# A change to a kernel

A Trainium2 kernel in raw Bass. Each change is traced through the code before it is run; then its result is given, and at the end why.

## The inputs

From the reference program:

~~~python
kernel_name = 'mk_conv_attn_hybrid_d2_conv_nhwc128_8b78d5'
~~~

The reference program's inputs, by name, type and shape:

~~~text
x: float32 [4, 32, 128, 128]
L0_conv_key_w: float32 [1, 16, 16, 9, 2]
L0_conv_key_skip_w: float32 [1, 16]
L0_conv_key_skip_b: float32 [16]
L0_conv_query_w: float32 [1, 16, 16, 9, 2]
L0_conv_query_skip_w: float32 [1, 16]
L0_conv_query_skip_b: float32 [16]
L0_conv_value_w: float32 [1, 16, 16, 9, 2]
L0_conv_value_skip_w: float32 [1, 16]
L0_conv_value_skip_b: float32 [16]
L0_conv_proj_w: float32 [16, 1, 32, 17, 2]
L0_conv_proj_skip_w: float32 [16, 1]
L0_conv_proj_skip_b: float32 [1]
L0_conv_norm1_g: float32 [1]
L0_conv_norm1_b: float32 [1]
L0_conv_attn_norm_g: float32 [1]
L0_conv_attn_norm_b: float32 [1]
L0_conv_norm2_g: float32 [1]
L0_conv_norm2_b: float32 [1]
L0_conv_mixer_w1: float32 [1, 1, 32, 17, 2]
L0_conv_mixer_skip_w1: float32 [1, 1]
L0_conv_mixer_skip_b1: float32 [1]
L0_conv_mixer_norm_g1: float32 [1]
L0_conv_mixer_norm_b1: float32 [1]
L0_conv_mixer_w2: float32 [1, 1, 32, 17, 2]
L0_conv_mixer_skip_w2: float32 [1, 1]
L0_conv_mixer_skip_b2: float32 [1]
L0_conv_mixer_norm_g2: float32 [1]
L0_conv_mixer_norm_b2: float32 [1]
L0_conv_mixer_out_g: float32 [1]
L0_conv_mixer_out_b: float32 [1]
L1_attn_rotation_params: float32 [16384]
L1_attn_entangle_params: float32 [16384]
L1_attn_Wq: float32 [128, 128]
L1_attn_Wk: float32 [128, 128]
L1_attn_Wv: float32 [128, 128]
L1_ffn_router_w: float32 [128, 8]
L1_ffn_router_b: float32 [8]
L1_ffn_expert_w: float32 [8, 128, 128]
L1_ffn_expert_b: float32 [8, 128]
~~~

## The kernel

This version passes the check below. Parts that the changes do not touch are left out, as marked.

~~~python
from contextlib import ExitStack
import numpy as np
import concourse.bass as bass
from concourse import mybir
F32 = mybir.dt.float32
F32R = mybir.dt.float32r
F16 = mybir.dt.float16
ALU = mybir.AluOpType
ACT = mybir.ActivationFunctionType
AX = mybir.AxisListType
P = 128
NB, NT, NH, NW = 4, 32, 128, 128
NI = NB * NT
# ... lines 14 to 17 left out
FM = 2 * K17
ROWS = 2 * K17
NM = ROWS * K17
MT = [(m, min(P, NM - m)) for m in range(0, NM, P)]
LOWT = 4
HC = 34
# ... lines 24 to 29 stand in the diff
SEQ = NT * NH
KT = SEQ // P
QC = 512
NQC = SEQ // QC
EXPERTS = 8
# ... lines 35 to 39 left out
def tables():
# ... lines 41 to 45 left out
    idft = np.zeros((P, P))
# ... lines 47 to 49 left out
    batch = np.kron(np.eye(NB), np.ones((NT, NT))) / NT
    low = np.zeros((ROWS, K17))
# ... lines 52 to 54 left out
    low[0, 0] = 1
    lowm = np.zeros(P * len(MT))
    lowm[:NM] = 64 * low.ravel()
    var = np.zeros((2, K17, 2, K17))
# ... lines 59 to 64 left out
    house = np.eye(P) - 2.0 / (axis @ axis) * np.outer(axis, axis)
    house[:, P - 1] = 0.0
    pick = np.zeros((P, 2))
# ... lines 68 to 75 stand in the diff
        at += a.shape[1]
    return np.concatenate([a for _, a in parts], 1).astype(np.float32), where
class Names(dict):
# ... lines 79 to 82 left out
class Chain:
    def __init__(self, eng, sem):
        self.eng, self.sem, self.n, self.off = eng, sem, 0, 0
    def step(self, ins):
        ins.then_inc(self.sem, 1)
        self.n += 1
        self.eng.wait_ge(self.sem, self.off + self.n)
    def enter(self, it, per):
        self.before, self.per = self.n, per
        self.off = it * per
    def leave(self, count):
        assert self.n - self.before == self.per, (self.n - self.before, self.per)
        self.n = self.before + self.per * count
        self.off = 0
def reached(eng, sem, value):
    if not (isinstance(value, int) and value <= 0):
        eng.wait_ge(sem, value)
def over(ap, axis, n):
    shape = list(ap.shape)
    return ap.unsqueeze(axis).to_broadcast(shape[:axis] + [n] + shape[axis:])
def semaphores(nc, held, stage, names):
    made = {n: nc.alloc_semaphore(f"{stage}_{n}") for n in names.split()}
    held.extend(made.values())
    return Names(made)
def memory(nc, ctx, where):
    m = Views()
    def sb(scope, name, shape, dtype=F32):
        return scope.enter_context(nc.sbuf_tensor(name, shape, dtype))
    m.b = sb(ctx, "images_b", [P, NI, NW])
    keep = sb(ctx, "keep", [P, where['pick'][1]])
    m.keep = keep
    m.ident = keep[:, 0:P]
# ... lines 115 to 118 left out
    m.sc = small[:, 0:len(SCALARS)]
    m.skips = small[:, 32:96]
    m.biases = small[:, 96:144]
    m.col = small[:, 144:176]
    m.gram = small[:, 176:208]
    m.pair = [ctx.enter_context(nc.psum_tensor(f"banks_{i}", [P, 1024], F32))[:, :] for i in range(4)]
    m.ps = [m.pair[i // 2][:, i % 2 * 512:i % 2 * 512 + 512] for i in range(8)]
# ... lines 126 to 128 left out
    with ExitStack() as l0:
        m.a = sb(l0, "images_a", [P, NI, NW])
        c0 = where['dft'][0]
        m.tab = sb(l0, "table", [P, where['var'][1] - c0])
        def tab(name, rows=P):
# ... lines 134 to 136 left out
        m.dft17 = m.dft.rearrange("p (s k) -> p s k", s=2)[:, :, 0:K17]
        m.rows, m.cols, m.batch, m.low, m.var = tab('rows', FM), tab('cols', FM), tab('batch'), tab('low'), tab('var')
# ... lines 139 to 142 left out
        m.coef = pair[:, 1, :].rearrange("p (x y) -> p x y", x=FM)
        mixw = sb(l0, "mixer_weights", [P, 2 * NM])
        m.mixw = mixw[:, :].rearrange("p (r k c) -> p r k c", r=ROWS, c=2)
        f = sb(l0, "features", [P, FQ * FQ])
        m.ft = f[:, :].rearrange("p (x y) -> p x y", x=FQ)
        m.half17 = f[:, 0:P * FM].rearrange("p (t x) -> p t x", t=P)
# ... lines 149 to 155 stand in the diff
        m.modesT = r[:, 0:1280].rearrange("p (k c t) -> p k c t", k=5, c=2)
# ... lines 157 to 168 stand in the diff
    m.probT = b[:, 8448:10496].rearrange("p (h t) -> p h t", h=HEADS)
    m.probD = b[:, 0:2048].rearrange("p (h t) -> p h t", h=HEADS)
    m.mixD = b[:, 2048:2176]
    m.mixT = b[:, 2176:2304]
# ... lines 173 to 189 left out
        m.wt = sb(l1, "weights", [P, 2, QW])
        m.wH = sb(l1, "weights_high", [P, DEEP, QW], F16)
        m.wL = sb(l1, "weights_low", [P, DEEP, QW], F16)
        m.oS = sb(l1, "sums", [P, QW])
# ... lines 194 to 218 left out
        m.root = sb(l1, "roots", [P, 8])
    with ExitStack() as l2:
# ... lines 221 to 237 left out
        m.fac = sb(l2, "row_factors", [P, 4, NI])
        m.g1 = sb(l2, "gate_sums", [P, 2, NI])
        m.logit, m.ex, m.cnt, m.win = (t[:, :, :, :].rearrange("p a b c -> p (a b c)").rearrange("p (t e) -> p t e", e=EXPERTS)
# ... lines 241 to 247 stand in the diff
    with nc.Block() as block:
        @block.sync
        def _(sp):
            for q in range(4):
                sp.dma_start(m.a[:, q * Q:q * Q + Q, :], x[:, q * Q:q * Q + Q, :]).then_inc(s.x, 16)
            sp.wait_ge(s.ready, 1)
            for q in range(4):
                sp.dma_start(tok[:, q * Q:q * Q + Q, :], m.a[:, q * Q:q * Q + Q, :]).then_inc(s.stored, 16)
            sp.wait_ge(s.stored, 64)
        @block.gpsimd
        def _(pool):
# ... lines 259 to 268 stand in the diff
                    src = ins[n]
                    if len(src.shape) == 2:
                        src = src.rearrange("a b -> (a b)")
                    act.dma_start(m.sc[:, i:i + 1], src.partition_broadcast(P)).then_inc(s.scalars, 16)
                for i, n in enumerate(['query', 'key', 'value', 'proj']):
                    w = ins[f'L0_conv_{n}_skip_w'].rearrange("a b -> (a b)")
                    act.dma_start(m.skips[:, 16 * i:16 * i + 16], w.partition_broadcast(P)).then_inc(s.scalars, 16)
                    if n == 'proj':
                        w = ins['L0_conv_proj_w'][:, 0]
                        act.dma_start(m.wraw[48:64, 0:16], w[:, 0:16]).then_inc(s.weights, 16)
                        act.dma_start(m.wraw[48:64, K17 + 1:ROWS], w[:, 31:15:-1]).then_inc(s.weights, 16)
# ... lines 280 to 283 left out
                    act.dma_start(m.wraw[16 * i:16 * i + 16, 0:8, 0:9], w[:, 0:8]).then_inc(s.weights, 16)
                    act.dma_start(m.wraw[16 * i:16 * i + 16, K17 + 1:K17 + 9, 0:9], w[:, 15:7:-1])\
                        .then_inc(s.weights, 16)
                load_mixer(act, m, ins, 1, s.weights)
            act.wait_ge(s.added, 1)
# ... lines 289 to 300 stand in the diff
            pe.matmul(m.ps[1][:, 0:32], m.batch, m.spare[:, 352:384], start=True, stop=True).then_inc(s.averaged, 1)
        @block.vector
        def _(vec):
            c = Chain(vec, s.v)
            gs = m.spare[:, 0:192].rearrange("p (g k) -> p g k", g=32)
            two, mean, var, rstd, work = (m.spare[:, 192 + 32 * i:224 + 32 * i] for i in (0, 1, 5, 4, 6))
# ... lines 307 to 358 left out
def stage_forward(nc, held, m, tok):
    s = semaphores(nc, held, "forward", "in0 in1 in2 in3 first copied second scaled v")
    arrived = [s.in0, s.in1, s.in2, s.in3]
# ... lines 362 to 416 left out
    cc, cs, sc, ss = (f[:, a, 0:K17, b, 0:K17] for a in (0, 1) for b in (0, 1))
# ... lines 418 to 421 left out
    c.step(vec.scalar_tensor_tensor(out=im[:, 0:K17], in0=sc, scalar=-1.0, in1=cs, op0=ALU.mult, op1=ALU.subtract))
def stage_modes(nc, held, m):
    s = semaphores(nc, held, "modes", "v modes weights high turned copied gram")
# ... lines 425 to 515 left out
    s = semaphores(nc, held, "weights", "v")
# ... lines 517 to 569 left out
    w.r1, w.mix = m.wk[:, 640:656], m.wk[:, 656:688]
    w.r2, w.r3, w.one = m.wk[:, 720:736], m.wk[:, 800:816], m.wk[:, 880:912]
    return w
def stage_scores(nc, held, m):
    s = semaphores(nc, held, "scores", "v a p0 p1 p2 p3 used done sub exp cleared probs turned copied mixed mixc")
    w = weight_views(m)
    ready = [s.p0, s.p1, s.p2, s.p3]
    left = [(w.ar, 0), (w.ai, 1), (w.ar, 1), (w.an, 0)]
    with nc.Block() as block:
# ... lines 579 to 629 left out
        def _(act):
            for k in range(LOWT):
                if k:
                    act.wait_ge(s.used, 4 * (k - 1) + 4)
                a, part = left[3]
# ... lines 635 to 644 left out
        def _(pe):
# ... lines 646 to 659 left out
            for h in range(HEADS):
                mm = pe.transpose(m.ps[1 + h // 4][:, (h % 4) * P:(h % 4) * P + P], m.probD[:, h, :], m.ident)
                if h % 4 == 3:
                    mm.then_inc(s.turned, 1)
# ... lines 664 to 672 stand in the diff
    a = m.a[:, :, :].rearrange("p a b -> p (a b)")
    with nc.Block() as block:
        @block.tensor
        def _(pe):
            def body(it):
                for u in range(4):
                    i = it * 4 + u
                    reached(pe, s.added, i - 3)
                    pe.matmul(m.ps[u][:, :], m.mixA, a[:, bass.ds(i * 512, 512)], start=True, stop=True)\
                        .then_inc(s.mixed, 1)
# ... lines 683 to 685 left out
            for i, (k, q) in enumerate(steps):
                m0, n = MT[k]
                if i < 2:
                    pe.wait_ge(s.added, NCH)
                reached(pe, s.used, i - 2)
                for part in (0, 1):
                    mm = pe.matmul(m.ps[2 * (i % 3) + part][0:n, :], m.modes[:, part, m0:m0 + n],
                                   m.probT[:, 4 * q:4 * q + 4, :], start=True, stop=True)
                mm.then_inc(s.xm, 1)
# ... lines 695 to 714 stand in the diff
            for q in range(4):
                sp.dma_start(mix[:, 32 * q:32 * q + 32, :], m.a[:, 32 * q:32 * q + 32, :]).then_inc(s.stored, 16)
            sp.wait_ge(s.stored, 64)
        @block.vector
        def _(vec):
# ... lines 720 to 726 left out
            for i, (k, q) in enumerate(steps):
# ... lines 728 to 730 left out
                for j, (part, u) in enumerate([(0, w.ur), (1, w.ui), (0, w.ui), (1, w.ur)]):
                    src = m.ps[2 * (i % 3) + part][0:n, :].rearrange("p (h t) -> p h t", h=4)
                    ins = vec.tensor_tensor(m.zprod[0:n, i % 2, j], src, over(u[0:n, k, 4 * q:4 * q + 4], 2, P), ALU.mult)
                ins.then_inc(s.used, 1)
                if q == 3:
                    vec.wait_ge(s.summed, i + 1)
                    for part in (0, 1):
                        ins = vec.tensor_reduce(m.modesT[0:n, k, part, :], m.zsum[0:n, part].rearrange("p h t -> p t h"),
# ... lines 739 to 749 stand in the diff
                n = MT[k][1]
                pool.wait_ge(s.used, i + 1)
                if q == 0:
                    reached(pool, s.reduced, k)
                pool.tensor_tensor(m.zsum[0:n, 0, 4 * q:4 * q + 4], m.zprod[0:n, i % 2, 0], m.zprod[0:n, i % 2, 1], ALU.subtract)
                pool.tensor_tensor(m.zsum[0:n, 1, 4 * q:4 * q + 4], m.zprod[0:n, i % 2, 2], m.zprod[0:n, i % 2, 3], ALU.add)\
                    .then_inc(s.summed, 1)
def form_coefficients(vec, m, re, im):
    g = m.coef.rearrange("p (a x) (b y) -> p a x b y", a=2, b=2)
    re, im = (v.rearrange("p (r k) -> p r k", r=ROWS) for v in (re, im))
    rp, rn, ip, im_ = re[:, 0:K17], re[:, K17:ROWS], im[:, 0:K17], im[:, K17:ROWS]
    vec.tensor_tensor(g[:, 0, :, 0], rp, rn, ALU.add)
    vec.tensor_tensor(g[:, 1, :, 1], rn, rp, ALU.subtract)
# ... lines 763 to 781 stand in the diff
    with eng.Fori(1, NG // UN) as it:
        for u in range(UN):
            step(it * UN + u, u)
    for u in range(lag):
        step(NG + u, u)
def live(g):
    return not isinstance(g, int) or 0 <= g < NG
def group(images, g):
# ... lines 790 to 911 stand in the diff
    ones, total, mean, var = m.spare[:, 0:P], half[:, 0:128], half[:, 128:256], half[:, 256:384]
    root, root2, t = half[:, 384:512], half[:, 512:640], half[:, 640:768]
    dev = half[:, 768:1024].rearrange("p (t k) -> p t k", k=2)
    sc1, bi1, sc2, bi2, sa, sb = (m.aff[:, i, :] for i in range(6))
    def scalar(i):
        return m.sc[:, i:i + 1]
    with nc.Block() as block:
        @block.tensor
        def _(pe):
            pe.wait_ge(s.ones, 1)
            for i, src in enumerate([total, t]):
                pe.wait_ge(s.sums, i + 1)
                pe.matmul(m.ps[i][:, 0:P], ones, src, start=True, stop=True).then_inc(s.summed, 1)
        @block.scalar
        def _(act):
            for i, (dst, src) in enumerate([(root, var), (root2, t)][:2 if kind == 'proj' else 1]):
                act.wait_ge(s.added, i + 1)
                act.activation(dst, src if i else root, ACT.Sqrt).then_inc(s.rooted, 1)
        @block.vector
# ... lines 931 to 936 stand in the diff
            c.step(vec.tensor_tensor(dev, m.stat[:, :, 1::3], over(mean, 2, 2), ALU.subtract))
            c.step(vec.tensor_tensor(dev, dev, dev, ALU.mult))
            c.step(vec.tensor_tensor(t, dev[:, :, 0], dev[:, :, 1], ALU.add))
            c.step(vec.tensor_tensor(var, m.stat[:, :, 2], m.stat[:, :, 5], ALU.add))
            vec.scalar_tensor_tensor(out=t, in0=t, scalar=float(NW // 2), in1=var, op0=ALU.mult, op1=ALU.add)\
                .then_inc(s.sums, 1)
            vec.wait_ge(s.summed, 2)
            c.step(vec.tensor_scalar(var, m.ps[1][:, 0:P], 1.0 / PIX, None, ALU.mult))
            vec.tensor_scalar(root, var, EPS, None, ALU.add).then_inc(s.added, 1)
# ... lines 946 to 951 left out
            if kind == 'proj':
                c.step(vec.tensor_tensor(t, sc1, sc1, ALU.mult))
                c.step(vec.tensor_tensor(t, t, var, ALU.mult))
                vec.tensor_scalar(t, t, EPS, None, ALU.add).then_inc(s.added, 1)
                vec.wait_ge(s.rooted, 2)
                c.step(vec.reciprocal(root2, root2))
                c.step(vec.tensor_scalar(sc2, root2, scalar(4), None, ALU.mult))
# ... lines 959 to 965 stand in the diff
        @block.vector
        def _(vec):
            def step(t, u):
                if live(t):
                    for j in range(GRP):
                        img = bass.ds(t * GRP + j, 1)
                        e = vec.tensor_scalar(m.b[:, img, :], m.b[:, img, :], m.aff[:, 0, img], m.aff[:, 1, img],
                                              ALU.mult, ALU.add)
                    e.then_inc(s.normed, 1)
                g = t - 2
                if live(g):
                    vec.wait_ge(s.first, g + 1)
                    vec.tensor_copy(m.half17[:, bass.ds(g * GRP, GRP), :],
                                    m.ps[u % 2][:, 0:GRP * FM].rearrange("p (t x) -> p t x", t=GRP))\
                        .then_inc(s.copied, 1)
            sweep(vec, step, 2)
        @block.scalar
        def _(act):
            def step(t, u):
                act.wait_ge(s.normed, t + 1)
                reached(act, s.first, t - 1)
                for j in range(GRP):
                    img = bass.ds(t * GRP + j, 1)
                    e = act.activation(m.ust[:, u % 2, j, :], m.b[:, img, :].rearrange("p a w -> p (a w)"), ACT.Identity,
                                       scale=m.aff[:, 2, img], bias=m.aff[:, 3, img])
                e.then_inc(s.staged, 1)
            sweep(act, step, 0)
        @block.tensor
        def _(pe):
            def step(t, u):
                pe.wait_ge(s.staged, t + 1)
                reached(pe, s.copied, t - 1)
                for j in range(GRP):
                    mm = pe.matmul(m.ps[u % 2][:, j * FM:j * FM + FM], m.ust[:, u % 2, j, :], m.dft17,
                                   start=True, stop=True)
# ... lines 1001 to 1013 stand in the diff
            for r, (lo, hi) in enumerate(rounds):
                for xf in range(lo, hi):
# ... lines 1016 to 1027 stand in the diff
            for r, (lo, hi) in enumerate(rounds):
                vec.wait_ge(s.second, r + 1)
                e = vec.tensor_copy(m.feat[:, lo:hi, :].rearrange("p x y -> p (x y)"), m.ps[r][:, 0:(hi - lo) * FM])
                if r == 2:
# ... lines 1032 to 1042 left out
            g = m.coef.rearrange("p x y -> p (x y)")
            c.step(vec.tensor_tensor(wide, g, m.var, ALU.mult))
            c.step(vec.tensor_tensor_reduce(prod, wide, g, 1.0, 0.0, ALU.mult, ALU.add, var))
# ... lines 1046 to 1055 stand in the diff
    x_img = ins['x'].rearrange("b t h w -> h (b t) w")
    load = m.spare[:, 0:4 * 512].rearrange("p (s t w) -> p s t w", s=4, t=GRP)
    with nc.Block() as block:
# ... lines 1059 to 1069 left out
        def _(act):
            def step(t, u):
                for j in range(GRP):
                    img = bass.ds(t * GRP + j, 1)
                    a = m.a[:, img, :].rearrange("p a w -> p (a w)")
                    e = act.activation(a, a, ACT.Identity, scale=m.aff[:, 0, img], bias=m.aff[:, 1, img])
                e.then_inc(s.normed, 1)
# ... lines 1077 to 1087 left out
        def _(vec):
            def step(t, u):
                if live(t):
                    reached(vec, s.whole, t)
                    vec.wait_ge(s.normed, t + 1)
                    vec.wait_ge(s.partly, t + 1)
                    vec.tensor_tensor(group(m.b, t), group(m.b, t), group(m.a, t), ALU.add).then_inc(s.whole, 1)
                g = t - 1
                if live(g):
                    if isinstance(g, int) and g == NG - 1:
                        vec.wait_ge(s.whole, NG)
                    for j in range(GRP):
                        img = bass.ds(g * GRP + j, 1)
                        vec.bn_stats(m.st[:, img, :], m.b[:, img, :])
# ... lines 1102 to 1110 left out
    c.step(vec.scalar_tensor_tensor(out=dev, in0=q, scalar=1.0 / D, in1=dev, op0=ALU.mult, op1=ALU.add))
# ... lines 1112 to 1114 left out
def stage_maps(nc, held, m, ins):
# ... lines 1116 to 1119 left out
    size, root, fs = m.size, m.root, m.fs
    with nc.Block() as block:
        @block.sync
        def _(sp):
            for i, n in enumerate(names):
                src = ins[n]
# ... lines 1126 to 1207 left out
QW = 1024
QN = SEQ // QW
# ... lines 1210 to 1213 left out
PERQ = QW // P
# ... lines 1215 to 1244 left out
    full, free, row = [s.full0, s.full1], [s.free0, s.free1], [s.row0, s.row1]
# ... lines 1246 to 1250 left out
        bank, _, freed, n = side(key)
# ... lines 1252 to 1255 left out
        bank, filled, _, n = side(key)
# ... lines 1257 to 1467 left out
            def statistics(c, n):
                img = c * PERQ + n
                vec.wait_ge(s.done, img + 1)
                vec.bn_stats(m.st[:, img, :], m.b[:, img, :])
# ... lines 1472 to 1652 left out
            def step(t, u):
                act.wait_ge(s.turned, t + 1)
                reached(act, s.logits, t - 1)
                reached(act, s.stored, t - 1)
                act.copy(m.lnT[:, u % 2], banked(m, u % 2)).then_inc(s.copied, 1)
# ... lines 1658 to 1669 left out
            def step(t, u):
                if live(t):
                    reached(vec, s.turned, t - 1)
                    for j in range(GRP):
                        img = bass.ds(t * GRP + j, 1)
                        e = vec.tensor_scalar(m.ln[:, u % 2, j, :], m.b[:, img, :], m.fac[:, 0, img], m.fac[:, 1, img],
                                              ALU.subtract, ALU.mult)
                    e.then_inc(s.normed, 1)
                g, v = t - 2, u % 2
                if live(g):
                    vec.wait_ge(s.copied, g + 1)
                    vec.tensor_copy(group(m.lnA, g), m.lnT[:, v]).then_inc(s.stored, 1)
# ... lines 1682 to 1711 left out
    stored = [s.stored0, s.stored1]
# ... lines 1713 to 1726 left out
            def step(t, u):
                pe.wait_ge(s.low, t + 1)
                for j in range(GRP):
                    n = t * GRP + j
                    reached(pe, s.scaled_a, n - 1)
                    reached(pe, s.scaled_b, n - 1)
                    for h in (0, 1):
                        part = slice(512 * h, 512 * h + 512)
                        bank = m.ps[4 + 2 * (j % 2) + h][:, :]
                        pe.matmul(bank, m.lnH[:, u % 2, j, :], m.w8H[:, part], start=True, stop=False)
                        pe.matmul(bank, m.lnH[:, u % 2, j, :], m.w8L[:, part], start=False, stop=False)
                        mm = pe.matmul(bank, m.lnL[:, u % 2, j, :], m.w8H[:, part], start=False, stop=True)
                    mm.then_inc(s.tiles, 1)
# ... lines 1740 to 1745 left out
            def step(t, u):
                g = t - 1
                for j in range(GRP):
                    n = g * GRP + j
                    if j == 1 and live(t):
                        high(t, u)
                    if live(g):
                        act.wait_ge(s.tiles, n + 1)
                        reached(act, s.scaled_sum, n - 1)
                        for e in range(4):
                            o = act.activation(m.pb[:, j % 2, e, :], m.ps[5 + 2 * (j % 2)][:, e * D:e * D + D], ACT.Copy,
                                               scale=gates(n, 4 + e, 1))
                        o.then_inc(s.scaled_b, 1)
# ... lines 1759 to 1764 left out
            def step(t, u):
                for j in range(GRP):
                    n = t * GRP + j
                    if live(t):
                        pool.wait_ge(s.scaled_a, n + 1)
                        pool.wait_ge(s.scaled_b, n + 1)
                        reached(pool, s.reduced, n - 1)
                        pool.tensor_tensor(m.pc[:, j % 2], m.pa[:, j % 2], m.pb[:, j % 2], ALU.add)\
                            .then_inc(s.scaled_sum, 1)
                    if j == 1 and live(t - 1):
                        residual(t - 1, (u - 1) % 2)
# ... lines 1776 to 1806 left out
def build(nc, ins, const, where, out, upto=99):
    with ExitStack() as ctx:
        tok = nc.dram_tensor("tokens_scratch", (NI, NH, NW), F32, kind="Internal").ap()
        mix = nc.dram_tensor("mixed_scratch", (NI, NH, NW), F32, kind="Internal").ap()
        m = memory(nc, ctx, where)
        held = []
# ... lines 1813 to 1833 left out
        for i, stage in enumerate(stages[:upto]):
# ... lines 1835 to 1845 left out
def kernel(**inputs):
# ... lines 1847 to 1850 left out
    for name in NAMES:
        a = np.ascontiguousarray(inputs[name])
        arrays[f"in_{name}"] = a
        ins[name] = nc.dram_tensor(f"in_{name}", a.shape, mybir.dt.from_np(a.dtype), kind="ExternalInput").ap()
    table, where = tables()
    arrays["tables"] = table
    const = nc.dram_tensor("tables", table.shape, F32, kind="ExternalInput").ap()
# ... lines 1858 to 1861 left out
~~~

## The check

Each version is built for the chip and then run in the instruction-level simulator with its race detector on. The run must end, and the outputs must be finite and agree with the reference within bounds. A version can fail by a data race, a semaphore race, a deadlock, NaN or inf, wrong values, a read of memory that it has not written, or a refusal by the build. The simulator fills memory that was never written with NaN and refuses most reads of bytes that still belong to an earlier tile. The race detector takes semaphore waits and drains, with what follows from them, as order. Queue order serves between TensorE's matmuls and transposes, except in the row-tile case below; on another engine it does not order a compute instruction's write after an earlier compute instruction's read, whatever the distance. It also counts as data races, when nothing orders them, two engines on one PSUM bank and 32-partition quadrant, reads included; two matmuls from different row tiles of one tiling mode into one bank and quadrant; and two Pool instructions in which different Q7 cores both read or both write the same 16 partitions, the cores being counted from each operand's start partition. A wait on an engine's compute instruction covers its earlier compute instructions. Most reads of SBUF or PSUM bytes last written under another tensor's name are refused, padding included.

## Change 1, to the kernel above

~~~diff
--- before.py
+++ after.py
@@ -24,6 +24,8 @@
 GRP = 4
 NG = NI // GRP
 UN = 4
+TRIPLES = (NI + 2) // 3
+QUADS = (TRIPLES + 3) // 4
 PIX = NH * NW
 EPS = 1e-5
 D = 128
@@ -68,8 +70,12 @@
     pick[P - 1, 0] = 1.0
     def on_all(a):
         return np.broadcast_to(a.reshape(1, -1), (P, a.size))
+    three = np.zeros((P, 3, P))
+    for j in range(3):
+        three[FM * j:FM * j + FM, j] = idft[:FM]
     parts = [('ident', np.eye(P)), ('tie', on_all(tie)), ('house', house), ('pick', pick), ('dft', dft), ('rows', idft), ('cols', idft * twice),
-             ('batch', batch), ('low', lowm.reshape(len(MT), P).T), ('var', on_all(var))]
+             ('batch', batch), ('low', lowm.reshape(len(MT), P).T), ('var', on_all(var)),
+             ('three', three.reshape(P, 3 * P))]
     at, where = 0, {}
     for name, a in parts:
         where[name] = (at, at + a.shape[1])
@@ -149,7 +155,8 @@
         g = sb(l0, "spare", [P, HC * P])
         m.spare = g[:, :]
         m.gramT = g[:, :].rearrange("p (c t) -> p c t", c=HC)
-        m.coefT = g[0:FM, :].rearrange("p (x t) -> p x t", x=FM)
+        m.coefH, m.coefL = (g[0:FM, 2 * NI * FM // 4 * i:2 * NI * FM // 4 * (i + 1)].bitcast(F16)
+                            .rearrange("p (t x) -> p t x", t=NI) for i in (0, 1))
         m.modes = sb(l0, "modes", [P, 2, NM])
         r = sb(l0, "transposed", [P, 1920])
         m.turned = r[:, :]
@@ -157,12 +164,19 @@
         m.wT = r[:, 1280:1920].rearrange("p (k c h) -> p k c h", k=5, c=2)
         m.stat = r[:, 0:768].rearrange("p (t s) -> p t s", t=P)
         m.aff = r[:, 768:768 + 8 * P].rearrange("p (k t) -> p k t", k=8)
-        m.stage = sb(l0, "coef_stage", [P, 2, (GRP - 1) * FM + P])
-        m.half = sb(l0, "half_inverse", [P, 2, GRP * NW])
+        m.halfH = sb(l0, "half_inverse_high", [P, 2, GRP * NW], F16)[0:3 * FM]
+        m.halfL = sb(l0, "half_inverse_low", [P, 2, GRP * NW], F16)[0:3 * FM]
+        m.rowsH = sb(l0, "rows_high", [P, 3, P], F16)[0:3 * FM]
+        m.rowsL = sb(l0, "rows_low", [P, 3, P], F16)[0:3 * FM]
+        m.colsH = sb(l0, "cols_high", [P, P], F16)[0:FM]
+        m.colsL = sb(l0, "cols_low", [P, P], F16)[0:FM]
+        m.unity = sb(l0, "unity", [P, P])[:, :]
         m.ust = shared[:, :].rearrange("p (s t w) -> p s t w", s=2, t=GRP)
-        m.tmp = m.modes[:, :, 0:GRP * NW].rearrange("p s (t w) -> p s t w", t=GRP)
+        m.tmp = m.modes[:, :, 0:GRP * NW]
     b = m.b[:, :, :].rearrange("p a b -> p (a b)")
     m.half33 = b[:, 0:P * FQ].rearrange("p (t x) -> p t x", t=P)
+    m.three = b[:, 0:3 * P].rearrange("p (j h) -> p j h", j=3)[0:3 * FM]
+    m.square = b[:, 0:FM * FM]
     m.load = b[:, 12804:12804 + 2048].rearrange("p (s t w) -> p s t w", s=4, t=GRP)
     m.prod = b[:, 0:8192].rearrange("p (k h t) -> p k h t", k=4, h=HEADS)
     m.hg = b[:, 8448:8448 + FQ * FQ]
@@ -241,7 +255,7 @@
                                        for t in (m.pa, m.pb, m.pc, m.y))
     return m
 def stage_tokens(nc, held, m, ins, tok, const):
-    s = semaphores(nc, held, "tokens", "tables x weights cleared scalars v sums averaged added rooted stored ready")
+    s = semaphores(nc, held, "tokens", "tables x weights cleared scalars v sums averaged added rooted stored ready split")
     x = ins['x'].rearrange("b t h w -> (b t) h w")
     Q = NH // 4
     nt = m.keep.shape[1]
@@ -259,10 +273,19 @@
             pool.memset(m.wraw, 0.0).then_inc(s.cleared, 1)
             pool.memset(m.mixw, 0.0).then_inc(s.cleared, 1)
             pool.memset(m.turned, 0.0)
+            pool.memset(m.unity, 1.0)
+            pool.wait_ge(s.tables, 48)
+            pool.tensor_copy(m.rowsH, m.three).then_inc(s.split, 1)
+            pool.tensor_copy(m.colsH, m.cols).then_inc(s.split, 1)
+            pool.wait_ge(s.split, 2)
+            pool.tensor_tensor(m.rowsL, m.three, m.rowsH, ALU.subtract).then_inc(s.split, 1)
+            pool.tensor_tensor(m.colsL, m.cols, m.colsH, ALU.subtract).then_inc(s.split, 1)
+            pool.wait_ge(s.split, 4)
         @block.scalar
         def _(act):
             act.dma_start(m.keep[:, :], const[:, 0:nt]).then_inc(s.tables, 16)
-            act.dma_start(m.tab[:, :], const[:, nt:]).then_inc(s.tables, 16)
+            act.dma_start(m.tab[:, :], const[:, nt:nt + m.tab.shape[1]]).then_inc(s.tables, 16)
+            act.dma_start(m.b[:, 0:3, :].rearrange("p a b -> p (a b)"), const[:, nt + m.tab.shape[1]:]).then_inc(s.tables, 16)
             act.wait_ge(s.cleared, 2)
             with nc.allow_non_contiguous_dma(reason="skip weights and biases, a few numbers"):
                 for i, n in enumerate(SCALARS):
@@ -289,12 +312,12 @@
             act.activation(m.spare[:, 320:352], m.spare[:, 320:352], ACT.Sqrt).then_inc(s.rooted, 1)
             act.wait_ge(s.added, 2)
             act.activation(m.col[:, 4:5], m.col[:, 3:4], ACT.Sqrt).then_inc(s.rooted, 1)
-            act.wait_ge(s.tables, 32)
+            act.wait_ge(s.tables, 48)
             act.wait_ge(s.weights, 16 * 10)
             act.wait_ge(s.scalars, 16 * (len(SCALARS) + 7))
         @block.tensor
         def _(pe):
-            pe.wait_ge(s.tables, 32)
+            pe.wait_ge(s.tables, 48)
             pe.wait_ge(s.sums, 1)
             pe.matmul(m.ps[0][:, 0:32], m.batch, m.spare[:, 192:224], start=True, stop=True).then_inc(s.averaged, 1)
             pe.wait_ge(s.sums, 2)
@@ -664,9 +687,10 @@
             pe.wait_ge(s.probs, 2)
             pe.transpose(m.ps[5][:, 0:P], m.mixD, m.ident).then_inc(s.mixed, 1)
             pe.wait_ge(s.mixc, 1)
-            pe.matmul(m.ps[6][:, 0:1], m.mixT, m.col[:, 1:2], start=True, stop=True).then_inc(s.mixed, 1)
+            pe.matmul(m.ps[6][:, 0:1], m.mixT, m.col[:, 1:2], start=True, stop=False)
+            pe.matmul(m.ps[6][:, 0:1], m.unity[0:1, :], m.col[0:1, 8:9], start=False, stop=True).then_inc(s.mixed, 1)
 def stage_mix(nc, held, m, mix):
-    s = semaphores(nc, held, "mix", "v mixed added stored xm used summed free reduced dc turned copied coef")
+    s = semaphores(nc, held, "mix", "v mixed added stored xm used summed free reduced turned copied")
     w = weight_views(m)
     NCH = PIX // 512
     steps = [(k, q) for k in range(len(MT)) for q in range(4)]
@@ -695,20 +719,17 @@
             for k, (m0, n) in enumerate(MT):
                 pe.wait_ge(s.reduced, k + 1)
                 if k == 0:
-                    pe.wait_ge(s.dc, 1)
                     pe.wait_ge(s.used, len(steps))
                 reached(pe, s.copied, k - 2)
                 for part in (0, 1):
                     mm = pe.transpose(m.ps[k % 3][:, part * P:part * P + n], m.modesT[0:n, k, part, :], m.ident[0:n, 0:n])
                 mm.then_inc(s.turned, 1)
-            turn_coefficients(pe, m, s, len(MT))
         @block.scalar
         def _(act):
             for k, (m0, n) in enumerate(MT):
                 act.wait_ge(s.turned, k + 1)
                 src = m.ps[k % 3][:, 0:2 * P].rearrange("p (c n) -> p c n", c=2)[:, :, 0:n]
                 act.copy(m.modes[:, :, m0:m0 + n], src).then_inc(s.copied, 1)
-            copy_coefficients(act, m, s, len(MT))
         @block.sync
         def _(sp):
             sp.wait_ge(s.added, NCH)
@@ -739,11 +760,8 @@
                                                 AX.X, ALU.add)
                     ins.then_inc(s.reduced, 1)
             vec.wait_ge(s.reduced, len(MT))
-            vec.tensor_scalar(m.modesT[0:1, 0, 0, :], m.modesT[0:1, 0, 0, :], m.col[0:1, 8:9], None, ALU.add)\
-                .then_inc(s.dc, 1)
             vec.wait_ge(s.copied, len(MT))
             form_coefficients(vec, m, m.modes[:, 0], m.modes[:, 1])
-            vec.drain().then_inc(s.coef, 1)
         @block.gpsimd
         def _(pool):
             for i, (k, q) in enumerate(steps):
@@ -763,19 +781,6 @@
     vec.tensor_tensor(g[:, 1, :, 0], im_, ip, ALU.subtract)
     return vec.scalar_tensor_tensor(out=g[:, 0, :, 1], in0=ip, scalar=-1.0, in1=im_, op0=ALU.mult, op1=ALU.subtract)
 COEF_BANKS = [list(range(i, min(FM, i + 4))) for i in range(0, FM, 4)]
-def turn_coefficients(pe, m, s, base):
-    pe.wait_ge(s.coef, 1)
-    for r, xs in enumerate(COEF_BANKS):
-        if r > 2:
-            pe.wait_ge(s.copied, base + r - 2)
-        for j, xf in enumerate(xs):
-            mm = pe.transpose(m.ps[3 + r % 3][0:FM, j * P:j * P + P], m.coef[:, xf, :], m.ident)
-        mm.then_inc(s.turned, 1)
-def copy_coefficients(act, m, s, base):
-    for r, xs in enumerate(COEF_BANKS):
-        act.wait_ge(s.turned, base + r + 1)
-        act.copy(m.coefT[:, xs[0]:xs[-1] + 1, :].rearrange("p x t -> p (x t)"),
-                 m.ps[3 + r % 3][0:FM, 0:P * len(xs)]).then_inc(s.copied, 1)
 def sweep(eng, step, lag):
     for u in range(UN):
         step(u, u)
@@ -790,122 +795,217 @@
     return images[:, bass.ds(g * GRP, GRP), :]
 def banked(m, bank):
     return m.ps[bank][:, :].rearrange("p (t w) -> p t w", t=GRP)
+def image_sets():
+    return [(q, j, [g for g in range(4 * q, min(4 * q + 4, TRIPLES)) if 3 * g + j < NI])
+            for q in range(QUADS) for j in range(3)]
 def stage_inverse(nc, held, m, kind, mix=None, ins=None):
-    s = semaphores(nc, held, "inverse_" + kind, "in0 in1 in2 in3 staged cols colsc rows used stats "
-                   "lin pre ready saved first copied weights")
+    s = semaphores(nc, held, "inverse_" + kind, "in0 in1 in2 in3 v sized rooted total scaled turned high low first bhigh "
+                   "blow rows used stats lin ready saved forward copied weights")
     arrived = [s.in0, s.in1, s.in2, s.in3]
+    sets = image_sets()
     dest = m.a if kind == 'mix2' else m.b
+    up, down = m.col[:, 25:26], m.col[:, 26:27]
+    gain = {'proj': m.col[:, 26:27], 'mix1': m.col[:, 20:21], 'mix2': m.col[:, 21:22]}[kind]
+    def images(store, b):
+        q, j, gs = sets[b]
+        return store[:, 12 * q + j:12 * q + j + 3 * len(gs) - 2:3, :]
+    def width(b):
+        return len(sets[b][2])
+    def spread(flat, n):
+        return flat[:, 0:n * NW].rearrange("p (t w) -> p t w", t=n)
     with nc.Block() as block:
         @block.sync
         def _(sp):
             if kind == 'proj':
                 mix_img = mix.rearrange("t h w -> h t w")
-                def load(t, u):
-                    reached(sp, s.used, t - UN + 1)
-                    sp.dma_start(group(m.b, t), mix_img[:, bass.ds(t * GRP, GRP), :]).then_inc(arrived[u], 16)
-                sweep(sp, load, 0)
+                for q in range(QUADS):
+                    if q >= 4:
+                        sp.wait_ge(s.used, 3 * (q - 3))
+                    t = slice(12 * q, min(NI, 12 * q + 12))
+                    sp.dma_start(m.b[:, t, :], mix_img[:, t, :]).then_inc(arrived[q % 4], 16)
             if kind == 'mix1':
                 load_mixer(sp, m, ins, 2, s.weights)
                 sp.wait_ge(s.weights, 32)
         @block.gpsimd
         def _(pool):
-            pool.memset(m.stage[:, :, GRP * FM:], 0.0)
-            def step(t, u):
-                if live(t):
-                    reached(pool, s.cols, t - 1)
-                    pool.tensor_copy(m.stage[0:FM, u % 2, 0:GRP * FM].rearrange("p (t x) -> p t x", t=GRP),
-                                     m.coefT[:, :, bass.ds(t * GRP, GRP)].rearrange("p x t -> p t x"))\
-                        .then_inc(s.staged, 1)
-                g = t - 2
-                if kind == 'mix1' and live(g):
-                    pool.wait_ge(s.ready, g + 1)
-                    pool.tensor_copy(group(m.a, g), m.ust[:, u % 2]).then_inc(s.saved, 1)
-            sweep(pool, step, 2 if kind == 'mix1' else 0)
+            if kind == 'mix1':
+                for b in range(len(sets)):
+                    pool.wait_ge(s.ready, b + 1)
+                    pool.tensor_scalar(images(m.a, b), m.ust[:, b % 2, 0:width(b)], m.sc[:, 10:11], m.col[:, 23:24],
+                                       ALU.mult, ALU.add).then_inc(s.saved, 1)
         @block.tensor
         def _(pe):
-            def step(t, u):
-                if live(t):
-                    pe.wait_ge(s.staged, t + 1)
-                    reached(pe, s.colsc, t - 1)
-                    for j in range(GRP):
-                        mm = pe.matmul(m.ps[u % 2][:, j * NW:j * NW + NW],
-                                       m.stage[0:FM, u % 2, j * FM:j * FM + P], m.cols, start=True, stop=True)
-                    mm.then_inc(s.cols, 1)
-                g = t - 1
-                if live(g):
-                    pe.wait_ge(s.colsc, g + 1)
-                    reached(pe, s.pre if kind == 'mix1' else s.used, g - 1)
-                    pe.matmul(m.ps[2 + (u - 1) % 2][:, :], m.rows, m.half[0:FM, (u - 1) % 2, :], start=True, stop=True)\
-                        .then_inc(s.rows, 1)
-                g = t - 3
-                if kind == 'mix1' and live(g):
-                    pe.wait_ge(s.ready, g + 1)
-                    reached(pe, s.copied, g - 1)
-                    for j in range(GRP):
-                        mm = pe.matmul(m.ps[4 + (u - 3) % 2][:, j * FM:j * FM + FM], m.ust[:, (u - 3) % 2, j, :],
-                                       m.dft17, start=True, stop=True)
-                    mm.then_inc(s.first, 1)
-            sweep(pe, step, 3 if kind == 'mix1' else 1)
+            def first(q):
+                if q == 0:
+                    pe.wait_ge(s.high, len(COEF_BANKS))
+                    pe.wait_ge(s.low, len(COEF_BANKS))
+                if q >= 2:
+                    pe.wait_ge(s.blow, q - 1)
+                for i, g in enumerate(range(4 * q, min(4 * q + 4, TRIPLES))):
+                    n = min(3, NI - 3 * g)
+                    part = m.ps[q % 2][0:n * FM, i * NW:i * NW + NW]
+                    ch, cl = (c[:, 3 * g:3 * g + n, :].rearrange("p t x -> p (t x)") for c in (m.coefH, m.coefL))
+                    pe.matmul(part, ch, m.colsH, start=True, stop=False)
+                    pe.matmul(part, ch, m.colsL, start=False, stop=False)
+                    mm = pe.matmul(part, cl, m.colsH, start=False, stop=True)
+                mm.then_inc(s.first, 1)
+            def second(b):
+                q, j, gs = sets[b]
+                if j == 0:
+                    pe.wait_ge(s.blow, q + 1)
+                if b >= 4:
+                    pe.wait_ge(s.used, b - 3)
+                out = m.ps[2 + b % 4][:, 0:len(gs) * NW]
+                part = slice(0, len(gs) * NW)
+                pe.matmul(out, m.rowsH[:, j, :], m.halfH[:, q % 2, part], start=True, stop=False)
+                pe.matmul(out, m.rowsL[:, j, :], m.halfH[:, q % 2, part], start=False, stop=False)
+                pe.matmul(out, m.rowsH[:, j, :], m.halfL[:, q % 2, part], start=False, stop=True).then_inc(s.rows, 1)
+            def forward(b):
+                pe.wait_ge(s.ready, b + 1)
+                if b >= 2:
+                    pe.wait_ge(s.copied, b - 1)
+                for i in range(width(b)):
+                    mm = pe.matmul(m.ps[6 + b % 2][:, i * FM:i * FM + FM], m.ust[:, b % 2, i, :], m.dft17,
+                                   start=True, stop=True)
+                mm.then_inc(s.forward, 1)
+            if kind == 'proj':
+                pe.wait_ge(s.sized, 1)
+                pe.matmul(m.ps[0][:, 0:1], m.unity, m.col[:, 24:25], start=True, stop=True).then_inc(s.total, 1)
+            for r, xs in enumerate(COEF_BANKS):
+                if r >= 6:
+                    pe.wait_ge(s.high, r - 5)
+                    pe.wait_ge(s.low, r - 5)
+                for i, xf in enumerate(xs):
+                    mm = pe.transpose(m.ps[2 + r % 6][0:FM, i * P:i * P + P], m.coef[:, xf, :], m.ident)
+                mm.then_inc(s.turned, 1)
+            first(0)
+            first(1)
+            for b in range(len(sets)):
+                second(b)
+                if kind == 'mix1' and b >= 2:
+                    forward(b - 2)
+                q, j, _ = sets[b]
+                if j == 2 and q + 2 < QUADS:
+                    first(q + 2)
+            if kind == 'mix1':
+                forward(len(sets) - 2)
+                forward(len(sets) - 1)
         @block.scalar
         def _(act):
-            def step(t, u):
-                if live(t):
-                    act.wait_ge(s.cols, t + 1)
-                    reached(act, s.rows, t - 1)
-                    act.copy(m.half[0:FM, u % 2, :], m.ps[u % 2][0:FM, :]).then_inc(s.colsc, 1)
-                g = t - 2
-                if kind == 'mix1' and live(g):
-                    act.wait_ge(s.pre, g + 1)
-                    reached(act, s.first, g - 1)
-                    reached(act, s.saved, g - 1)
-                    act.activation(m.ust[:, u % 2], m.tmp[:, u % 2], ACT.Gelu).then_inc(s.ready, 1)
-                g = t - 3
-                if kind == 'mix1' and live(g):
-                    act.wait_ge(s.first, g + 1)
-                    act.copy(m.half17[:, bass.ds(g * GRP, GRP), :],
-                             m.ps[4 + (u - 3) % 2][:, 0:GRP * FM].rearrange("p (t x) -> p t x", t=GRP))\
-                        .then_inc(s.copied, 1)
-            sweep(act, step, 3 if kind == 'mix1' else 0)
+            def half(q):
+                act.wait_ge(s.first, q + 1)
+                if q >= 2:
+                    act.wait_ge(s.rows, 3 * (q - 1))
+                whole = min(4, (NI - 12 * q) // 3) * NW
+                e = act.copy(m.halfH[:, q % 2, 0:whole], m.ps[q % 2][0:3 * FM, 0:whole])
+                if q == QUADS - 1:
+                    e = act.copy(m.halfH[0:2 * FM, q % 2, whole:whole + NW], m.ps[q % 2][0:2 * FM, whole:whole + NW])
+                e.then_inc(s.bhigh, 1)
+            def copied(b):
+                act.wait_ge(s.forward, b + 1)
+                n = width(b)
+                act.copy(images(m.half17, b), m.ps[6 + b % 2][:, 0:n * FM].rearrange("p (t x) -> p t x", t=n))\
+                    .then_inc(s.copied, 1)
+            if kind == 'proj':
+                act.wait_ge(s.scaled, 1)
+                act.activation(down, m.col[:, 27:28], ACT.Sqrt).then_inc(s.rooted, 1)
+                act.wait_ge(s.scaled, 2)
+            for r, xs in enumerate(COEF_BANKS):
+                act.wait_ge(s.turned, r + 1)
+                n = len(xs)
+                dst = m.coefH[:, :, xs[0]:xs[0] + n].rearrange("p t x -> p x t")
+                src = m.ps[2 + r % 6][0:FM, 0:n * P].rearrange("p (x t) -> p x t", x=n)
+                act.activation(dst, src, ACT.Copy, scale=up[0:FM] if kind == 'proj' else 1.0).then_inc(s.high, 1)
+            half(0)
+            half(1)
+            for b in range(len(sets)):
+                if kind == 'mix1':
+                    act.wait_ge(s.used, b + 1)
+                    if b >= 2:
+                        act.wait_ge(s.forward, b - 1)
+                        act.wait_ge(s.saved, b - 1)
+                    act.activation(m.ust[:, b % 2, 0:width(b)], spread(m.tmp[:, b % 2], width(b)), ACT.Gelu).then_inc(s.ready, 1)
+                    if b >= 2:
+                        copied(b - 2)
+                q, j, _ = sets[b]
+                if j == 2 and q + 2 < QUADS:
+                    half(q + 2)
+            if kind == 'mix1':
+                copied(len(sets) - 2)
+                copied(len(sets) - 1)
         @block.vector
         def _(vec):
-            def step(t, u, it):
-                if kind == 'mix1' and live(t):
-                    reached(vec, s.ready, t - 1)
-                    for j in range(GRP):
-                        img = t * GRP + j
-                        e = vec.tensor_scalar(m.tmp[:, u % 2, j, :], m.b[:, bass.ds(img, 1), :],
-                                              m.aff[:, 4, bass.ds(img, 1)], m.aff[:, 5, bass.ds(img, 1)],
-                                              ALU.mult, ALU.add)
-                    e.then_inc(s.lin, 1)
-                g = t - 1
-                if live(g):
-                    if kind != 'mix1':
-                        reached(vec, s.used, g)
-                    vec.wait_ge(s.rows, g + 1)
-                    y = banked(m, 2 + (u - 1) % 2)
-                    if kind == 'proj':
-                        vec.wait_ge(arrived[(u - 1) % UN], (it + (1 if u else 0)) * 16)
-                        vec.tensor_tensor(group(m.b, g), group(m.b, g), y, ALU.add).then_inc(s.used, 1)
-                    elif kind == 'mix1':
-                        vec.wait_ge(s.lin, g + 1)
-                        vec.tensor_tensor(m.tmp[:, (u - 1) % 2], m.tmp[:, (u - 1) % 2], y, ALU.add).then_inc(s.pre, 1)
-                    else:
-                        vec.scalar_tensor_tensor(out=group(m.a, g), in0=group(m.a, g), scalar=m.sc[:, 10:11], in1=y,
-                                                 op0=ALU.mult, op1=ALU.add).then_inc(s.used, 1)
-                g = t - 2
-                if kind != 'mix1' and live(g):
-                    if isinstance(g, int) and g == NG - 1:
-                        vec.wait_ge(s.used, NG)
-                    for j in range(GRP):
-                        img = g * GRP + j
-                        vec.bn_stats(m.stat[:, bass.ds(img, 1), :], dest[:, bass.ds(img, 1), :])
-            for u in range(UN):
-                step(u, u, 0)
-            with vec.Fori(1, NG // UN) as it:
-                for u in range(UN):
-                    step(it * UN + u, u, it)
-            for u in range(2):
-                step(NG + u, u, NG // UN)
+            c = Chain(vec, s.v)
+            def half(q):
+                vec.wait_ge(s.bhigh, q + 1)
+                whole = min(4, (NI - 12 * q) // 3) * NW
+                e = vec.tensor_tensor(m.halfL[:, q % 2, 0:whole], m.ps[q % 2][0:3 * FM, 0:whole], m.halfH[:, q % 2, 0:whole],
+                                      ALU.subtract)
+                if q == QUADS - 1:
+                    tail = slice(whole, whole + NW)
+                    e = vec.tensor_tensor(m.halfL[0:2 * FM, q % 2, tail], m.ps[q % 2][0:2 * FM, tail],
+                                          m.halfH[0:2 * FM, q % 2, tail], ALU.subtract)
+                e.then_inc(s.blow, 1)
+            def linear(b):
+                if b >= 2:
+                    vec.wait_ge(s.ready, b - 1)
+                q, j, gs = sets[b]
+                for i in range(len(gs)):
+                    img = 12 * q + j + 3 * i
+                    e = vec.tensor_scalar(m.tmp[:, b % 2, i * NW:i * NW + NW], m.b[:, img, :], m.aff[:, 4, img:img + 1],
+                                          m.aff[:, 5, img:img + 1], ALU.mult, ALU.add)
+                e.then_inc(s.lin, 1)
+            def statistics(b):
+                vec.wait_ge(s.used, b + 1)
+                q, j, gs = sets[b]
+                for i in range(len(gs)):
+                    img = 12 * q + j + 3 * i
+                    vec.bn_stats(m.stat[:, img, :], dest[:, img, :])
+            def combine(b):
+                vec.wait_ge(s.rows, b + 1)
+                n = width(b)
+                y = spread(m.ps[2 + b % 4], n)
+                if kind == 'proj':
+                    if sets[b][1] == 0:
+                        q = sets[b][0]
+                        vec.wait_ge(arrived[q % 4], 16 * (q // 4 + 1))
+                    x = images(m.b, b)
+                elif kind == 'mix1':
+                    vec.wait_ge(s.lin, b + 1)
+                    x = spread(m.tmp[:, b % 2], n)
+                else:
+                    x = images(m.a, b)
+                vec.scalar_tensor_tensor(out=x, in0=y, scalar=gain, in1=x, op0=ALU.mult, op1=ALU.add).then_inc(s.used, 1)
+            if kind == 'proj':
+                g = m.coef.rearrange("p x y -> p (x y)")
+                vec.tensor_tensor_reduce(m.square, g, g, 1.0, 0.0, ALU.mult, ALU.add, m.col[:, 24:25]).then_inc(s.sized, 1)
+                vec.wait_ge(s.total, 1)
+                vec.tensor_scalar(m.col[:, 27:28], m.ps[0][:, 0:1], 2.0 ** -18, 1e-30, ALU.mult, ALU.add).then_inc(s.scaled, 1)
+                vec.wait_ge(s.rooted, 1)
+                vec.reciprocal(up, down).then_inc(s.scaled, 1)
+                vec.wait_ge(s.scaled, 2)
+            for r, xs in enumerate(COEF_BANKS):
+                vec.wait_ge(s.high, r + 1)
+                n = len(xs)
+                dst, high = (t[:, :, xs[0]:xs[0] + n].rearrange("p t x -> p x t") for t in (m.coefL, m.coefH))
+                src = m.ps[2 + r % 6][0:FM, 0:n * P].rearrange("p (x t) -> p x t", x=n)
+                vec.scalar_tensor_tensor(out=dst, in0=src, scalar=up[0:FM] if kind == 'proj' else 1.0, in1=high,
+                                         op0=ALU.mult, op1=ALU.subtract).then_inc(s.low, 1)
+            half(0)
+            half(1)
+            if kind == 'mix1':
+                linear(0)
+            for b in range(len(sets)):
+                if kind == 'mix1' and b + 1 < len(sets):
+                    linear(b + 1)
+                combine(b)
+                if kind != 'mix1' and b >= 1:
+                    statistics(b - 1)
+                q, j, _ = sets[b]
+                if j == 2 and q + 2 < QUADS:
+                    half(q + 2)
+            if kind != 'mix1':
+                statistics(len(sets) - 1)
 def stage_factors(nc, held, m, kind):
     s = semaphores(nc, held, "factors_" + kind, "v ones sums summed added rooted")
     half = m.spare[:, 128:2176]
@@ -931,6 +1031,11 @@
         def _(vec):
             c = Chain(vec, s.v)
             vec.memset(ones, 1.0).then_inc(s.ones, 1)
+            if kind == 'proj':
+                vec.tensor_tensor(m.col[:, 22:23], scalar(7), scalar(9), ALU.add)
+                vec.tensor_tensor(m.col[:, 23:24], scalar(11), scalar(13), ALU.add)
+                vec.tensor_scalar(m.col[:, 20:21], scalar(8), 2.0 ** -8, None, ALU.mult)
+                vec.tensor_scalar(m.col[:, 21:22], scalar(12), 2.0 ** -8, None, ALU.mult)
             vec.tensor_tensor(total, m.stat[:, :, 1], m.stat[:, :, 4], ALU.add).then_inc(s.sums, 1)
             vec.wait_ge(s.summed, 1)
             c.step(vec.tensor_scalar(mean, m.ps[0][:, 0:P], 1.0 / (2 * P), None, ALU.mult))
@@ -959,7 +1064,7 @@
                 c.step(vec.tensor_scalar(t, sc2, scalar(3), None, ALU.mult))
                 c.step(vec.tensor_scalar(bi2, t, -1.0, scalar(5), ALU.mult, ALU.add))
                 vec.tensor_scalar(sa, sc2, scalar(6), None, ALU.mult)
-                vec.tensor_scalar(sb, bi2, scalar(6), None, ALU.mult)
+                vec.tensor_scalar(sb, bi2, scalar(6), m.col[:, 22:23], ALU.mult, ALU.add)
 def stage_attended(nc, held, m):
     s = semaphores(nc, held, "attended", "normed staged first copied")
     with nc.Block() as block:
@@ -1001,13 +1106,12 @@
                 mm.then_inc(s.first, 1)
             sweep(pe, step, 0)
 def stage_mixer(nc, held, m, i):
-    s = semaphores(nc, held, f"mixer{i}", "v second added rooted coef turned copied")
+    s = semaphores(nc, held, f"mixer{i}", "v second added rooted")
     rounds = [(0, 12), (12, 24), (24, 34)]
     zr, zi, t1, t2 = (m.spare[:, NM * k:NM * k + NM] for k in range(4))
     wide = m.spare[:, 4 * NM:4 * NM + FM * FM]
     prod = m.spare[:, 0:FM * FM]
-    k0 = 6 if i == 1 else 10
-    var, root, fac, con = (m.col[:, 16 + j:17 + j] for j in range(4))
+    var, root, fac = (m.col[:, 16 + j:17 + j] for j in range(3))
     with nc.Block() as block:
         @block.tensor
         def _(pe):
@@ -1016,12 +1120,10 @@
                     mm = pe.matmul(m.ps[r][:, (xf - lo) * FM:(xf - lo) * FM + FM], m.half17[:, :, xf], m.dft17,
                                    start=True, stop=True)
                 mm.then_inc(s.second, 1)
-            turn_coefficients(pe, m, s, 0)
         @block.scalar
         def _(act):
             act.wait_ge(s.added, 1)
             act.activation(root, var, ACT.Sqrt).then_inc(s.rooted, 1)
-            copy_coefficients(act, m, s, 0)
         @block.vector
         def _(vec):
             c = Chain(vec, s.v)
@@ -1046,10 +1148,9 @@
             vec.tensor_scalar(var, var, EPS, None, ALU.add).then_inc(s.added, 1)
             vec.wait_ge(s.rooted, 1)
             c.step(vec.reciprocal(root, root))
-            c.step(vec.tensor_tensor(fac, root, m.sc[:, k0 + 2:k0 + 3], ALU.mult))
-            c.step(vec.tensor_tensor(con, m.sc[:, k0 + 1:k0 + 2], m.sc[:, k0 + 3:k0 + 4], ALU.add))
+            c.step(vec.tensor_scalar(fac, root, 2.0 ** 8, None, ALU.mult))
             c.step(vec.tensor_scalar(g, g, fac, None, ALU.mult))
-            vec.tensor_copy(g[:, 0:1], con).then_inc(s.coef, 1)
+            vec.memset(g[:, 0:1], 0.0)
 def stage_residual(nc, held, m, ins):
     s = semaphores(nc, held, "residual", "in0 in1 in2 in3 normed partly whole")
     arrived = [s.in0, s.in1, s.in2, s.in3]
~~~

### Trace

1. The hunks in order.
- Constants: `TRIPLES = 130 // 3 = 43`, `QUADS = 46 // 4 = 11`.
- `tables()`: a new last part `three`, 384 columns, with `idft[:34]` at partitions 34j.
- `memory`: `coefT` becomes F16 `coefH`/`coefL` in `spare`. `stage` and `half` go. `halfH/L`, `rowsH/L`, `colsH/L` and `unity` arrive. `m.three = b[:, 0:384]` and `m.square = b[:, 0:FM*FM]` are views of `images_b`.
- `stage_tokens`: a third table DMA into `m.b[:, 0:3, :]`, `tables` waits of 48, and Pool splits with semaphore `split`.
- `stage_scores`: a second matmul adds `m.col[0:1, 8:9]` in `ps[6]`.
- `stage_mix`: the DC add, the `dc`/`coef` semaphores and the coefficient transposes go.
- `stage_inverse`: rewritten over 33 sets, banks 0 to 7, and loads by `QUADS`.
- `stage_factors`: columns 20 to 23 are written, and `sb` takes a second scalar.
- `stage_mixer`: `fac` is `root * 2**8`, DC becomes 0, and the transposes move out.

2. Does the new table DMA line up? `m.tab` spans `where['dft'][0]` to `where['var'][1]`, and `three` follows `var`, so `const[:, nt + m.tab.shape[1]:]` is 384 columns into 3 images of 128. The destination belongs to the tensor that `m.three` reads. `pool.wait_ge(s.tables, 48)` is the full count of three DMAs, so no partial landing can satisfy it. Vector's lines in this block are left out. `wraw` must survive the forward stage, whose `half33` covers `b[:, 0:8448]`, so it cannot lie on `three`.

3. The Pool splits. `rowsH` and `colsH` are copied, then `wait_ge(s.split, 2)`, then the subtractions read them, so the read-after-write is held. All operands start at partition 0, so each Q7 core keeps its own partitions. Pool may write F16 in SBUF. `unity` is memset earlier and covered by the wait on 4. These close.

4. Space. Removed: 2·230·4 + 2·512·4 = 5936 bytes. Added: 2·2048 + 2·768 + 2·256 + 512 = 6656. Growth is 720 bytes, and the total cannot be formed because several allocations are left out.

5. Scores: `mixT` with `start=True, stop=False`, then `unity[0:1, :]` (K=1, M=128) with `start=False`. The output is the same [128,1], so the second adds `col[0,8]` to every image row. The old path put the same number in the DC mode, whose basis the mixers also used for a plain constant (`tensor_copy(g[:, 0:1], con)`). The writer of column 8 is left out. Nothing printed contradicts this.

6. Mixer and factor arithmetic. Before, `fac = root * sc[8]` or `sc[12]`. Now it is `root * 256`, with gain columns 20 and 21 carrying `2**-8` times `sc[8]` and `sc[12]`. The mixer 1 constant `sc[7] + sc[9]` sits in `sb`. The mixer 2 constant `sc[11] + sc[13]` is added with `sc[10]` in Pool's save. Is `col[:, 22:23]` read unordered by the `sb` line? Several `c.step` waits on later Vector instructions lie between, and such a wait covers the earlier ones.

7. Indices in the inverse. For q=0, j=0: `images` slices 0:10:3, giving 0, 3, 6, 9. For q=5, j=1: 61, 64, 67, 70. For q=10 the widths are 3, 3, 2: 120:127:3, 121:128:3 and 122:126:3, all in bounds. `coefH` is 2176 fp32 columns bitcast to 4352 F16 = 128·34, and both halves fill the 4352 columns of `spare`.

8. Tail of q=10. `whole = min(4, 8 // 3) * 128 = 256`; the tail at 256:384 is written on 68 partitions only. `second` reads 102 partitions. Partitions 68 to 101 hold finite data from q=8 in slot 0, and `rowsH[:, j]` is zero there for j=0 and 1. Set j=2 has width 2 and never reads the tail. This closes without NaN.

9. Waits around the banks. `first(2)` reuses bank 0 after `wait_ge(s.blow, 1)`. Vector's `half` waits on `bhigh`, so ACT has left the bank. ACT `half(2)` waits for `rows` 3, which PE has given through `second(2)`. For coefficient banks, r=6 reuses bank 2 after `high` 1 and `low` 1. `second(0)` writes bank 2 only after `first(0)` saw all `high` and `low` (9 each). `second(4)` waits for `used` 1. In mix1, bank 6 for `forward(2)` waits for `copied` 1. ACT's `copied(b-2)` at b=2 waits for `forward` 1, which PE gives after `second(2)`. No cycle appears.

10. The `proj` opening has an added Vector instruction: `vec.tensor_tensor_reduce(m.square, g, g, 1.0, 0.0, ALU.mult, ALU.add, m.col[:, 24:25])`. Its elementwise output is `m.square`, that is `m.b` flat columns 0 to 1155, images 0 to 8 and the first 132 bytes-sized-words region beyond.

11. Correction to step 10: 1156 = 9·128 + 4, so it covers images 0 to 8 and four columns of image 9, on all 128 partitions. Who else touches those bytes in this block? SP, for `proj`, runs q=0 with `if q >= 4: sp.wait_ge(...)` false, and issues `sp.dma_start(m.b[:, t, :], mix_img[:, t, :])` with t = 0:12, flat columns 0 to 1535.

12. Is there an edge either way? SP's first four DMAs wait on nothing inside the block. Vector's square precedes any wait: its first is `vec.wait_ge(s.total, 1)`, and the only `arrived` wait is in `combine`, at `vec.wait_ge(arrived[q % 4], 16 * (q // 4 + 1))`, long after. The square signals `s.sized`, on which only PE waits. So the DMA write of images 0 to 11 and Vector's write of columns 0 to 1155 are unordered. If the square landed later, images 0 to 9 would carry squares of coefficients. If it ran first the values would survive, yet the overlap remains a race. Both are ordered after the previous stage, not against each other. The Trainium skill's overview says engines run in parallel and are ordered only by semaphores, which fits this pair.

13. Remaining places. The column 24 total goes through `ps[0]`: Vector reads it after `total`, and PE writes `ps[0]` again only after `high`, which follows `scaled` 2, so it is ordered. The scale `up` is finite through the `1e-30` term. In `mixer`, the final `memset` is on columns already held by `c.step` and ends the block.

14. Weighing. Everything before `inverse_proj` closes on the printed lines. The write-after-write between `m.square` and the q=0 load of `m.b` is unordered on every schedule, so the race detector should report it. Wrong values would need an unlucky timing and rank below it. The expected result is a data race in `inverse_proj`.

Verdict before the run: it fails with a data race (chance of passing: 5 in 100).

### Result

The version failed with a data race.

~~~text
RaceCondition: Single-core race (core 0)
WRITE(images_b) without proper synchronization with prior op WRITE(images_b) that updates inverse_proj_in0 to 16, but this WRITE only waited on inverse_proj_in0 >= 0. The prior op is SDMA packets on HWDGE queue of SP (qSPDynamicHW) engines 0,1,2,3,4,5,6,7,8,9,10,11,12,13,14,15 (#44 on engine 0).
Prior Instruction I-1971 :  SP DMACopy out=[dt.float32@images_b_set:[[16384, 128], [128, 12], [1, 128]]] in=[dt.float32@mixed_scratch_set:[[128, 128], [16384, 12], [1, 128]]] queue=qSPDynamicHW mode=Copy oob_is_err=True cce_op=AluOpType.bypass single_packet=False ant_dge_precooked=True  update:S[inverse_proj_in0]+=16
Current Instruction I-2371 : DVE TENSOR_TENSOR_REDUCE out=[dt.float32@images_b_set:[[16384, 128], [1, 1156]], dt.float32@small_set+168:[[208, 128], [1, 1]]] in=[dt.float32@pair_set+1156:[[2312, 128], [1, 1156]], dt.float32@pair_set+1156:[[2312, 128], [1, 1156]], 0, 1] isa_opcode=174 verify=True op_name=TENSOR_TENSOR_REDUCE rd1_en=True subdim=0 shape=CustomDveShape.TTSS imm2=0.0 row=1 perf_max=0 stateful=False 
~~~

## Trying a fix

Step 12 found this fault: I-1971 is its q=0 load, 12 images of `images_b`, and I-2371 its `m.square` write of 1156 columns, having waited only for `inverse_proj_in0 >= 0`. The repair can supply one edge; SP can take it from the existing `sized` increment.

~~~diff
--- before.py
+++ after.py
@@ -819,4 +819,5 @@
             if kind == 'proj':
                 mix_img = mix.rearrange("t h w -> h t w")
+                sp.wait_ge(s.sized, 1)
                 for q in range(QUADS):
                     if q >= 4:
~~~

The load now follows completion of the square, whose values nobody reads, so images 0 to 9 keep the loaded data. Vector's reduce needs nothing from SP, hence no cycle; `sized` has one increment and no space changes. Later q=4 loads already wait for `used`. What remains is a fault hidden behind this stop: the split arithmetic, the strided sets or the mixer stages, whose printed waits appear complete. Chance of passing: 83 in 100.

The patched version passed the check.

The pass confirms the repair: the load waits on `s.sized`, so its data lands after the square on every schedule. This cures the fault (the patched version was not run on a chip). It gives up the overlap of the square with all four early loads, although only q=0 shares bytes. Giving the square `m.modes` would keep that overlap: 2·578 = 1156 columns, which printed lines leave unused in `proj`. That was not tried.

## Why change 1 failed

The check takes waits and drains as order, and the Trainium skill's DMA page adds that only the full semaphore increment means the data has landed. The old `proj` load also started unwaited, but Vector touched `m.b` only after `arrived`, so the load had no rival.

A chip is exposed too (not run): engines and DMA run independently, and squares landing over loaded images would corrupt them.

The trace in hindsight. The forecast was right, and by the true cause. Step 12 decided it. Step 10's "132 bytes-sized-words region" is false: 1156 = 9·128 + 4, so four columns of image 9; step 11 corrects it. The recounts of steps 4, 7 and 8 hold (5936 and 6656 bytes; sets of 3, 3 and 2 images at q=10; the tail on 68 partitions).

Step 2 inferred that `wraw` cannot lie on `three`, and step 5 left the writer of `col[0, 8]` unseen, so step 14's "closes on the printed lines" claims too much for the part before `inverse_proj`. The pass of the patched version, which adds one wait, settles for the check the doubts on waits, tail, space and the constants' values. Step 13's finding on `ps[0]` stands.

To carry over. When a new instruction has an output that nobody reads, treat that scratch as a real write: every other read or write of any of the same bytes, by an engine or a DMA, must be ordered before it or after it. A prefetch DMA that starts in the same block without a wait, while the engine has not yet waited on its semaphore, is one such access.
